# A change to a kernel

A Trainium2 kernel in raw Bass. Each change is traced through the code before it is run; then its result is given, and at the end why.

## The inputs

From the reference program:

~~~python
kernel_name = 'mk_adj_preln_d4_adj_r2_88bc3b'
~~~

The reference program's inputs, by name, type and shape:

~~~text
x: float32 [1354, 512]
adj: float32 [1354, 1354]
L1_gnn_adj_scaling_factor: float32 []
L1_gnn_weight: float32 [512, 512]
L1_gnn_wgt_alpha: float32 []
L1_gnn_act_alpha: float32 []
L1_gnn_act_alpha2: float32 []
L2_gnn_W1: float32 [512, 64]
L2_gnn_W2: float32 [64, 64]
L2_gnn_W3: float32 [512, 64]
L2_gnn_U1_0: float32 [512, 512]
L2_gnn_U1_1: float32 [512, 512]
L2_gnn_U2_0: float32 [512, 512]
L2_gnn_U2_1: float32 [512, 512]
L2_gnn_gamma: float32 [512]
L2_gnn_beta: float32 [512]
L3_gnn_W: float32 [8, 512, 64]
L3_gnn_a1: float32 [8, 64]
L3_gnn_a2: float32 [8, 64]
L3_gnn_W1: float32 [256, 512]
L3_gnn_b1: float32 [256]
L3_gnn_W2: float32 [128, 256]
L3_gnn_b2: float32 [128]
L3_gnn_W3: float32 [256, 128]
L3_gnn_b3: float32 [256]
L3_gnn_W4: float32 [512, 256]
L3_gnn_b4: float32 [512]
~~~

## The kernel

This version passes the check below. Parts that the changes do not touch are left out, as marked.

~~~python
import concourse.bass as bass
from concourse import mybir
F32 = mybir.dt.float32
BF16 = mybir.dt.bfloat16
ALU = mybir.AluOpType
ACT = mybir.ActivationFunctionType
AX_X = mybir.AxisListType.X
N, D, P = 1354, 512, 128
NT = -(-N // P)
NP = NT * P
DC = D // P
HEADS, HD, ATTN = 8, 64, 64
# ... lines 13 to 16 left out
LEAD_ROWS = ((range(0, 2), range(9, NT)),) * 2
OWN_ROWS = range(2, 9)
# ... lines 19 to 21 left out
EPS = 1e-5
EARLY = 7
FAR = -1.0e30
ALPHA = 0.2
def build(nc, ins, out, spill, rows_dram):
    sem_names = """
# ... lines 28 to 30 left out
        p2_added p3_product p3_added p4_product p4_added q_a q_b xi_ready xi_turned xi_copied
        sup_done sup_a sup_b sup_c q_ready q_staged logits nmax exp_done pt_turned pt_copied
        att_done ln_stats ln_affine ln_tile pads_ready h3_ready h3_turned h3_copied g0_done g1_done qk_done
# ... lines 34 to 47 stand in the diff
    def region(words):
        at[0] += words
        assert at[0] <= WORDS, at[0]
        return at[0] - words
    def view(off, words):
        return arena[:, off:off + words]
    def nodes(off):
        return view(off, NT * D).rearrange("p (t d) -> p t d", d=D)
    oF = [region(NT * D) for _ in range(4)]
    F = [nodes(o) for o in oF]
# ... lines 58 to 60 left out
    oU = region(4224) + 128
    scratch0 = view(oE + NT * N, N // 2).bitcast(BF16)
    U = view(oU, 2 * DC * D).rearrange("p (u c d) -> p u c d", u=2, c=DC)
    oST = region(2 * NP)
    ST = [view(oST + b * NP, NP) for b in range(2)]
    STk = [s.rearrange("p (k n) -> p k n", n=P) for s in ST]
    oPT = region(2 * NP)
    PT = [view(oPT + b * NP, NP) for b in range(2)]
    QKT = view(region(NP), NP)
    oXA = region(2 * D)
    XA = [view(oXA + b * D, D) for b in range(2)]
    oHT = region(2 * D)
    HT = [view(oHT + b * D, D) for b in range(2)]
    HTc = [h.rearrange("p (c n) -> p c n", n=P) for h in HT]
    ones = view(region(P), P)
    oL = region(3 * NT * HEADS)
# ... lines 77 to 89 stand in the diff
    OWN_SCRATCH = [ps[:, 1536:1536 + N], scratch0]
    ACT_SCRATCH = [view(oHT + 704 * i, N // 2).bitcast(BF16) for i in range(2)]
    bound, signs, base = deg, rsum, rad
    def bank(i, w=512):
        return ps[:, i * 512:i * 512 + w]
# ... lines 95 to 103 left out
    stats = view(oQS, 6 * NT).rearrange("p (t s) -> p t s", s=6)
# ... lines 105 to 107 left out
    q16 = view(oE + 11 * NP // 2, NT * D // 2).bitcast(BF16).rearrange("p (t d) -> p t d", d=D)
    mean_var = view(oQS + 80, 2 * NT).rearrange("p (t j) -> p t j", j=2)
    SPLIT_AT = (3, 5, 7)
# ... lines 111 to 131 stand in the diff
    BY_POOL = [k for k in range(NT) if k not in BY_VECTOR]
    HEAD_BANKS = 5
    low = ps[:, 5 * 512:5 * 512 + N]
    sums = QKT[:, 0:N]
    heads2 = view(oE + 4 * NP, N)
# ... lines 137 to 144 stand in the diff
    c1 = view(oC + 300, NT * HEADS).rearrange("p (t h) -> p t h", h=HEADS)
    c2 = view(oC + 400, NT * HEADS).rearrange("p (t h) -> p t h", h=HEADS)
    abc = view(oC + 500, NT * 16).rearrange("p (t j) -> p t j", j=16)
# ... lines 148 to 156 left out
    def tiles(body, after_two=None):
        def run(e):
            body(0, 0, 0)
            body(1, 1, 0)
            if after_two:
                after_two()
            with e.Fori(1, NT // 2) as p:
                body(2 * p, 0, p)
                body(2 * p + 1, 1, p)
            body(NT - 1, 0, NT // 2)
        return run
    def two_back(e, sem, t, base=0):
        if not isinstance(t, int) or t >= 2:
            e.wait_ge(sem, t + (base - 1))
# ... lines 171 to 176 stand in the diff
        return 2.0 ** -min(r + 1, ROUNDS)
    def col(c, t):
        return c[:, bass.ds(t, 1)]
    def end_stage(e, i):
        e.drain().then_inc(stage[i], 1)
        e.wait_ge(stage[i], 5)
    TURNED = ([58, 60, 86, 88, 91, 94], [58, 60, 87, 90, 92, 95])
# ... lines 184 to 186 left out
    G0_KEPT = [4, 6, 7, 9, 11, 12, 14, 16, 17, 19, 21]
    G1_KEPT = [5, 7, 8, 10, 12, 13, 15, 17, 18, 20, 21]
# ... lines 189 to 194 stand in the diff
    MOVES = TRIALS - PAIR
    block = nc.Block()
    with block:
        @block.sync
        def _(e):
            def at_block(t, b):
                e.dma_start(ST[b], ins["adjT_blocks"][bass.ds(t, 1), :, :].rearrange("o p n -> (o p) n")).then_inc(S[f"at{b}_in"], 16)
            def split_block(t):
                if t >= 2:
                    e.wait_ge(S["a_rest"], t - 1)
                e.dma_start(PT[t % 2], ins["adjT_blocks"][t:t + 1, :, :].rearrange("o p n -> (o p) n")).then_inc(S[f"row{t % 2}_in"], 16)
            def load_at_blocks(used, first=0):
                for t in range(first, NT):
                    two_back(e, S[used], t)
                    at_block(t, t % 2)
# ... lines 210 to 215 stand in the diff
                if t >= 2:
                    e.wait_ge(S["deg_done"], t - 1)
                    e.wait_ge(S["rsum_done"], t - 1)
                e.dma_start(ST[b], ins["adj_rows"][t * P:(t + 1) * P, :]).then_inc(S[f"row{b}_in"], 16)
                e.dma_start(PT[b], ins["adjT_rows"][t * P:(t + 1) * P, :]).then_inc(S[f"row{b}_in"], 16)
            e.dma_start(scal[:, 0:5], ins["scalars"]).then_inc(S["scal_in"], 16)
            e.dma_start(w_raw.rearrange("p (c d) -> p c d", d=D), ins["L1_gnn_weight"].rearrange("(c p) d -> p c d", p=P)).then_inc(S["w_in"], 16)
# ... lines 223 to 233 left out
            e.dma_start(U[:, 0], ins["L2_gnn_U1_0"].rearrange("(c p) d -> p c d", p=P)).then_inc(S["u_in"], 16)
            e.dma_start(U[:, 1], ins["L2_gnn_U1_1"].rearrange("(c p) d -> p c d", p=P)).then_inc(S["u_in"], 16)
            e.wait_ge(S["p1_product"], NT)
            at_block(0, 0)
# ... lines 238 to 244 stand in the diff
            e.wait_ge(S["g1_done"], NT)
            e.dma_start(U[:, 0], ins["L2_gnn_U2_0"].rearrange("(c p) d -> p c d", p=P)).then_inc(S["u_in"], 16)
            e.dma_start(U[:, 1], ins["L2_gnn_U2_1"].rearrange("(c p) d -> p c d", p=P)).then_inc(S["u_in"], 16)
            e.wait_ge(S["att_done"], NT)
            load_at_blocks("p4_product")
# ... lines 250 to 275 stand in the diff
            def load_ab(h, b):
                for i in range(2):
                    e.dma_start(AB[b][i], rows_dram[bass.ds(h + 8 + 8 * i, 1), 0:N].to_broadcast([P, N])).then_inc(S[f"ab{b}_in"], 16)
            load_ab(0, 0)
            load_ab(1, 1)
            end_stage(e, 10)
            def inverse_rows(pair):
                mine = rows_dram[2 * pair:2 * pair + 2, :]
                e.wait_ge(S["head_kept"], 12 * (pair + 1))
                for u in range(2):
                    e.dma_start(mine[u:u + 1, :], QKT[u * HD:u * HD + 1, :]).then_inc(S["sums_out"], 16)
                e.wait_ge(S["sums_out"], 48 * pair + 32)
                e.dma_start(by_node, mine.rearrange("u (p k) -> p u k", k=NT)).then_inc(S["sums_in"], 16)
# ... lines 289 to 293 left out
                for u in range(2):
                    e.dma_start(inv[u * HD:(u + 1) * HD, :], mine[u:u + 1, 0:N].to_broadcast([HD, N])).then_inc(S["inv_in"], 16)
# ... lines 296 to 304 left out
            e.dma_start(m4, ins["M4"].rearrange("(c p) m -> p c m", p=P)).then_inc(S["mlp_in"], 16)
            e.dma_start(b4b, ins["b4_b"]).then_inc(S["mlp_in"], 16)
            e.dma_start(bcols[:, 0:5], ins["bcols"]).then_inc(S["mlp_in"], 16)
# ... lines 308 to 312 left out
            e.dma_start(out[full * P:N, :], F[0][0:N - full * P, full, :]).then_inc(S["out_stored"], 16)
            e.wait_ge(S["out_stored"], 48)
        @block.gpsimd
        def _(e):
# ... lines 317 to 327 stand in the diff
                e.memset(QS[b][0:ATTN, :], 0.0).then_inc(S["pads_ready"], 1)
            ops = [0]
            def step(ins_):
                ops[0] += 1
                ins_.then_inc(S["ctl"], 1)
                e.wait_ge(S["ctl"], ops[0])
            for s in range(2):
                e.wait_ge(S["exp_done"], NT * (s + 1))
                for g, rows in enumerate(LEAD_ROWS[s]):
# ... lines 337 to 340 left out
                    for j in range(TRIALS):
                        c = slice(rows[j % PAIR], rows[j % PAIR] + 1)
                        n = TRIALS * (2 * s + g) + j
# ... lines 344 to 355 stand in the diff
                    e.wait_ge(S["t_ready"], h * len(BY_POOL) + (i + 1))
                    e.tensor_tensor(out=TP[k % 4], in0=TP[k % 4], in1=maskT[:, k, 0:N], op=ALU.add).then_inc(S["t_masked"], 1)
        @block.scalar
        def _(e):
            roots = [0]
            def root_of(width_, first=0):
                roots[0] += 1
                e.wait_ge(S["sqrt_in"], roots[0])
                e.activation(root[:, first:first + width_], rad[:, first:first + width_], ACT.Sqrt).then_inc(S["sqrt_out"], 1)
            e.wait_ge(S["w12_done"], 1)
            e.activation(WQK[:, :, 0:ATTN], ps[:, 7 * 512:7 * 512 + DC * ATTN].rearrange("p (c m) -> p c m", m=ATTN), ACT.Copy).then_inc(S["w12_kept"], 1)
            def norm_relu(ready, i):
                e.wait_ge(S["ln_affine"], i + 1)
# ... lines 369 to 463 left out
            def move(s, g, j):
                t = LEAD_ROWS[s][g][j % PAIR]
                e.wait_ge(S["verdict"], TRIALS * (2 * s + g) + j + 1)
                e.activation(mid[:, t:t + 1], ge[:, t:t + 1], ACT.Identity, scale=width(j // PAIR + 1),
                             bias=mid[:, t:t + 1]).then_inc(S["lead_moved"], 1)
# ... lines 469 to 481 left out
            def turned(s, t):
                e.wait_ge(S["pt_turned"], NT * s + t + 1)
                if s or t >= 2:
                    e.wait_ge(S["att_done"], NT * s + t - 1)
                e.activation(ST[t % 2], ps[:, 0:NP], ACT.Copy).then_inc(S["pt_copied"], 1)
# ... lines 487 to 495 left out
            def scores(t):
                e.wait_ge(S["qk2_done"], t + 1)
                e.activation(QKT[:, t * P:(t + 1) * P], bank(6 + t % 2, P), ACT.Copy).then_inc(S["qk2_kept"], 1)
# ... lines 499 to 526 left out
            def visit_second(slot):
                for t in range(NT):
                    if XU_KEPT[t] == slot:
                        keep_xu(t)
                    if G2_KEPT[t] == slot:
# ... lines 532 to 537 stand in the diff
            lead(0, 1, visit_first)
# ... lines 539 to 547 left out
            stage_q(1, 0, 0)
# ... lines 549 to 583 stand in the diff
            end_stage(e, 10)
            def head(h):
# ... lines 586 to 588 left out
                e.activation(WS[b][:, :, b * HD:(b + 1) * HD], Wh[:, :, h * HD:(h + 1) * HD], ACT.Copy).then_inc(S["wh_staged"], 1)
# ... lines 590 to 627 left out
        def _(e):
            chain = [0]
            roots = [0]
            def link(ins_):
                chain[0] += 1
                ins_.then_inc(S["link"], 1)
                e.wait_ge(S["link"], chain[0])
            def ts(out_, in_, s1, s2, op0, op1=None):
                if op1 is None:
                    return e.tensor_scalar(out_, in_, s1, None, op0)
                return e.tensor_scalar(out_, in_, s1, s2, op0, op1)
# ... lines 639 to 647 left out
            def layer_norm_stats(src):
                def body(t, b, p):
                    e.bn_stats(out=stats[:, t, :], in_=src[:, t, :]).then_inc(S["ln_stats"], 1)
                return body
            def layer_norm_columns(i):
                e.wait_ge(S["ln_stats"], NT * (i + 1))
                me, se, mo, so = (stats[:, :, j] for j in (1, 2, 4, 5))
                link(e.tensor_tensor(out=lt[0], in0=me, in1=mo, op=ALU.add))
                link(e.tensor_tensor(out=lt[1], in0=me, in1=mo, op=ALU.subtract))
                link(e.tensor_tensor(out=lt[1], in0=lt[1], in1=lt[1], op=ALU.mult))
                link(e.tensor_tensor(out=lt[2], in0=se, in1=so, op=ALU.add))
                link(ts(lt[2], lt[2], 1.0 / D, EPS, ALU.mult, ALU.add))
                e.scalar_tensor_tensor(out=rad, in0=lt[1], scalar=0.25, in1=lt[2], op0=ALU.mult, op1=ALU.add).then_inc(S["sqrt_in"], 1)
                inverse_root(NT, lna)
                e.scalar_tensor_tensor(out=lnb, in0=lt[0], scalar=-0.5, in1=lna, op0=ALU.mult, op1=ALU.mult).then_inc(S["ln_affine"], 1)
# ... lines 663 to 695 left out
                e.tensor_scalar(col(rad, t), col(deg, t), 1e-30, None, ALU.max).then_inc(S["sqrt_in"], 1)
# ... lines 697 to 828 left out
            def add_p3(t):
                e.wait_ge(S["p3_product"], t + 1)
                e.wait_ge(S["g0_kept"], t + 1)
                e.scalar_tensor_tensor(out=F[2][:, t, :], in0=bank(6 + t % 2), scalar=rinv[:, t:t + 1], in1=F[2][:, t, :],
                                       op0=ALU.mult, op1=ALU.add).then_inc(S["p3_added"], 1)
            def add_p4(t):
                e.wait_ge(S["p4_product"], t + 1)
                e.wait_ge(S["xu_kept"], t + 1)
                e.scalar_tensor_tensor(out=F[0][:, t, :], in0=bank(6 + t % 2), scalar=rinv[:, t:t + 1], in1=F[0][:, t, :],
                                       op0=ALU.mult, op1=ALU.add).then_inc(S["p4_added"], 1)
            def add_attention(t):
                e.wait_ge(S["att_done"], NT + t + 1)
                e.wait_ge(S["rk_ready"], NT + t + 1)
                e.scalar_tensor_tensor(out=F[0][:, t, :], in0=bank(6 + t % 2), scalar=rk[:, t:t + 1], in1=F[0][:, t, :],
# ... lines 843 to 848 stand in the diff
                    e.wait_ge(S["pt_turned"], n - 1)
                Et, Pt, sc = E[:, t, :], PT[b][:, 0:N], ps[:, 1536:1536 + N + 1]
                e.scalar_tensor_tensor(out=Pt, in0=Et, scalar=col(hi, t), in1=Et, op0=ALU.is_gt, op1=ALU.mult,
                                       accum_out=col(Fm, t)).then_inc(S["pick0"], 1)
                e.wait_ge(S["pick0"], n + 1)
                e.tensor_tensor(out=Rem[b], in0=col(tau, t), in1=col(Fm, t), op=ALU.subtract).then_inc(S["pick1"], 1)
                e.scalar_tensor_tensor(out=Et, in0=Et, scalar=col(lo, t), in1=Et, op0=in_bracket, op1=ALU.mult).then_inc(S["pick1"], 1)
                e.wait_ge(S["pick1"], 2 * n + 2)
                e.tensor_tensor_scan(sc[:, 1:N + 1], Et, Pt, 0.0, ALU.add, ALU.subtract).then_inc(S["pick2"], 1)
                e.wait_ge(S["pick2"], n + 1)
                e.scalar_tensor_tensor(out=Et, in0=sc[:, 0:N], scalar=Rem[b], in1=Et, op0=ALU.is_lt, op1=ALU.mult).then_inc(S["pick3"], 1)
                e.wait_ge(S["pick3"], n + 1)
                e.scalar_tensor_tensor(out=Pt, in0=Pt, scalar=1.0, in1=Et, op0=ALU.mult, op1=ALU.max,
                                       accum_out=col(kept, t)).then_inc(S["keep_ready"], 1)
                e.wait_ge(S["keep_ready"], n + 1)
                e.reciprocal(col(rk, t), col(kept, t)).then_inc(S["rk_ready"], 1)
            def select_rows(s, rows):
                link(e.memset(ps[:, 1536:1537], 0.0))
                for t in rows:
# ... lines 868 to 873 stand in the diff
                begin_own(OWN_ROWS)
                for r in range(ROUNDS):
# ... lines 876 to 879 left out
                    if r == FIRST_PICK - 1:
                        end_lead(s, 0)
                        for i, t in enumerate(LEAD_ROWS[s][0]):
                            select_rows(s, (t,))
# ... lines 884 to 946 stand in the diff
            link(e.tensor_tensor(out=c1, in0=Dm, in1=es, op=ALU.add))
            link(e.scalar_tensor_tensor(out=c2, in0=c1, scalar=ALPHA, in1=c1, op0=ALU.mult, op1=ALU.max))
            link(e.tensor_tensor(out=abc[:, :, 0:8], in0=es, in1=c2, op=ALU.subtract))
# ... lines 950 to 955 stand in the diff
                e.reciprocal(by_node, by_node).then_inc(S["inverses"], 1)
# ... lines 957 to 960 left out
            def divide_last(pair):
                e.wait_ge(S["head_kept"], 12 * (pair + 1))
                e.reciprocal(sums, sums).then_inc(S["inverses"], 1)
# ... lines 964 to 971 left out
            def elu(pair):
                e.wait_ge(S["ev_exp"], pair + 1)
                dst = encT[:, pair, 0:N]
                e.scalar_tensor_tensor(out=dst, in0=neg, scalar=-1.0, in1=heads2, op0=ALU.add, op1=ALU.max).then_inc(S["enc_ready"], 1)
            def head(h):
# ... lines 977 to 982 left out
                for k in range(NT):
# ... lines 984 to 986 left out
                    if k - 1 in BY_VECTOR:
                        n = BY_VECTOR.index(k - 1) + 1
                        e.wait_ge(S["t_own"], h * len(BY_VECTOR) + n)
                        T = TP[(k - 1) % 4]
# ... lines 991 to 1007 left out
        def _(e):
# ... lines 1009 to 1092 left out
            def project(acc, turned, weights):
                for c in range(DC):
                    last = e.matmul(acc, turned[:, c, :], weights[:, c, :], start=(c == 0), stop=(c == DC - 1))
                return last
            def turn(acc, tile):
                for c in range(DC):
                    last = e.transpose(acc[:, c * P:(c + 1) * P], tile[:, c * P:(c + 1) * P], ident)
                return last
# ... lines 1101 to 1130 left out
            def turn_pt(n, b):
                e.wait_ge(S["keep_ready"], n + 1)
                if n:
                    e.wait_ge(S["pt_copied"], n)
                for k in range(NT):
                    last = e.transpose(ps[:, k * P:(k + 1) * P], PT[b][:, k * P:(k + 1) * P], ident)
                last.then_inc(S["pt_turned"], 1)
            def turn_xa(t):
                e.wait_ge(S["xa_ready"], t + 1)
                turn(bank(6 + t % 2), XA[t % 2]).then_inc(S["xa_turned"], 1)
# ... lines 1141 to 1146 stand in the diff
                if t >= 2:
                    e.wait_ge(S["z_added" if s else "qk2_kept"], t - 1)
# ... lines 1149 to 1160 stand in the diff
            e.wait_ge(S["u_in"], 32)
            for t in range(NT):
# ... lines 1163 to 1166 left out
                project(bank((6, 0)[t % 2]), XT(t), U[:, 0]).then_inc(S["g0_done"], 1)
                if t >= 2:
                    e.wait_ge(S["g1_kept"], t - 1)
                project(bank((7, 1)[t % 2]), XT(t), U[:, 1]).then_inc(S["g1_done"], 1)
# ... lines 1171 to 1184 left out
            for t in range(NT):
# ... lines 1186 to 1195 left out
                project(bank(2), XT(t), U[:, 1]).then_inc(S["g2_done"], 1)
            e.wait_ge(S["p4_added"], NT)
            e.wait_ge(S["g2_kept"], NT)
# ... lines 1199 to 1220 stand in the diff
            last.then_inc(S["ab_turned"], 1)
            end_stage(e, 10)
# ... lines 1223 to 1266 left out
def kernel(**inputs):
# ... lines 1268 to 1272 left out
    adj = np.pad(g["adj"], ((0, NP - N), (0, NP - N)))
    adjT = np.ascontiguousarray(adj.T)
# ... lines 1275 to 1280 stand in the diff
        "adjT_rows": adjT,
        "adjT_blocks": np.ascontiguousarray(adjT.reshape(NT, P, NT, P).transpose(2, 1, 0, 3)).reshape(NT, P, NP),
# ... lines 1283 to 1285 left out
        "L2_gnn_W2": g["L2_gnn_W2"], "L2_gnn_W3": g["L2_gnn_W3"],
        "L2_gnn_U1_0": g["L2_gnn_U1_0"], "L2_gnn_U1_1": g["L2_gnn_U1_1"],
# ... lines 1288 to 1294 stand in the diff
        "bcols": np.ascontiguousarray(np.concatenate([g["L3_gnn_b1"].reshape(2, P), g["L3_gnn_b2"].reshape(1, P),
                                                      g["L3_gnn_b3"].reshape(2, P)]).T),
    }
    nc = bacc.Bacc("TRN2", target_bir_lowering=False, num_devices=1)
    ins = {n: nc.dram_tensor(n, a.shape, mb.dt.from_np(a.dtype), kind="ExternalInput").ap() for n, a in arrays.items()}
    out = nc.dram_tensor("out", [N, D], F32, kind="ExternalOutput").ap()
    spill = nc.dram_tensor("x_spill", [NP, D], F32, kind="Internal").ap()
    rows = nc.dram_tensor("score_rows", [24, NP], F32, kind="Internal").ap()
# ... lines 1303 to 1305 left out
~~~

## The check

Each version is built for the chip and then run in the instruction-level simulator with its race detector on. The run must end, and the outputs must be finite and agree with the reference within bounds. A version can fail by a data race, a semaphore race, a deadlock, NaN or inf, wrong values, a read of memory that it has not written, or a refusal by the build. The simulator fills memory that was never written with NaN and refuses most reads of bytes that still belong to an earlier tile.

## Change 1, to the kernel above

~~~diff
--- before.py
+++ after.py
@@ -34,14 +34,14 @@
         g0_kept g1_kept xa_ready xa_turned xa_copied xu_done xu_kept g2_done qk2_done qk2_kept
         search_e search_s own_mid ctl lead_mid verdict lead_moved tally act_sum rk_ready g2_kept
         z_added qk_kept u_in x_spilled pick0 pick1 pick2 pick3 keep_ready gam_in beta_in x_beta
-        y_ready y_a x3_ready x_back h4_ready h4_turned h4_copied wh_done wh_kept wh_prod scores_kept
+        x3_ready x_back h4_ready h4_turned h4_copied wh_done wh_kept wa_done wa_kept scores_done scores_kept mask_sign
         ed_turned ed_row wcat_in mask_done rows_out db0_in db1_in dmax_step dmax_kept ab_ready
         ab_turned ab_rows ab_out ab0_in ab1_in wh_staged low_ready t_ready t_own p_exp t_masked
         t_masked_own p_used h0_ready h1_ready head_kept sums_out sums_in inverses inv_in ev_b ev_c ev_exp enc_ready mlp_in
         o1_done o1_kept o2_done o2_kept o3_done o3_kept y4_done out_a out_ready out_stored
     """.split()
     S = {n: nc.alloc_semaphore(n) for n in sem_names}
-    stage = {i: nc.alloc_semaphore(f"stage{i}_ended") for i in (7, 8, 9, 10)}
+    stage = {i: nc.alloc_semaphore(f"stage{i}_ended") for i in (10,)}
     WORDS = 53208
     arena = nc.alloc_sbuf_tensor("arena", [P, WORDS], F32)
     at = [0]
@@ -77,13 +77,15 @@
     scratch1 = view(oHT + D, N // 2).bitcast(BF16)
     ident = view(region(P), P)
     identb = view(region(P // 2), P // 2).bitcast(BF16)
-    WQK = view(region(DC * P), DC * P).rearrange("p (c m) -> p c m", m=P)
+    oWQK = region(DC * P)
+    WQK = view(oWQK, DC * P).rearrange("p (c m) -> p c m", m=P)
     oQS = region(2 * P)
     QS = [view(oQS + b * P, P) for b in range(2)]
     scal = view(region(8), 8)
     cols = [view(region(NT), NT) for _ in range(18)]
     (deg, dinv, rsum, rinv, lna, lnb, rad, root, nmax, Zs, tau, lo, hi, Fm, mid, ge, kept, rk) = cols
     small = view(region(16), 16)
+    far = small[:, 15:16]
     Dst = [view(region(NT), NT) for _ in range(2)]
     Rem = [view(region(1), 1) for _ in range(2)]
     ps = nc.alloc_psum_tensor("ps", [P, 8 * 512], F32)
@@ -111,21 +113,24 @@
     BLOCKS_AT = (6, 8, 10)
     ROWS_IN = (192, 160)
     ROWS_AGAIN = (288, 240)
+    ROWS_LAST = (384, 320)
     mneg = view(oE, NT * NP // 2).bitcast(BF16).rearrange("p (t n) -> p t n", n=NP)
     maskT = view(oE + NT * NP // 2, NT * NP // 2).bitcast(BF16).rearrange("p (t n) -> p t n", n=NP)
-    gamma_b = view(oU + 3072, D)
-    beta_b = view(oU + 3584, D)
+    gamma_b = view(oU + 2048, D)
+    beta_b = view(oHT, D)
+    Wa = view(oU + 2560, DC * 16).rearrange("p (c j) -> p c j", j=16)
+    mask_raw = [QKT, view(oU + 2624, NP)]
+    WT = view(oF[2], DC * D).rearrange("p (q d) -> p q d", d=D)
+    a_heads = view(oF[2] + DC * D, 4 * DC).rearrange("p (q s u) -> p q s u", s=2, u=2)
     Wcat = view(oU, 2048).rearrange("p (c d) -> p c d", d=D)
-    a1b = view(oU + 2048, D)
-    a2b = view(oU + 2560, D)
-    Wh = F[1]
-    prod = [view(oU + 3072 + i * D, D) for i in range(2)]
-    encT = view(oF[2], DC * NP).rearrange("p (c n) -> p c n", n=NP)
+    Wh = F[2]
+    encT = view(oF[1], DC * NP).rearrange("p (c n) -> p c n", n=NP)
     AB = [[view(oF[3] + (2 * b + i) * NP, N) for i in range(2)] for b in range(2)]
     DB = [view(oF[3] + b * NP, N) for b in range(2)]
     WS = [view(oU + b * NP, NP).rearrange("p (k m) -> p k m", m=P) for b in range(2)]
-    oC = oF[2]
-    junk = [view(o + i * 704, N // 2).bitcast(BF16) for o, m in ((oST, 8), (oF[3] + 2 * NP, 4)) for i in range(m)]
+    oC = oF[3] + 3 * NP
+    junk = [view(o + i * 704, N // 2).bitcast(BF16) for o, m in ((oST, 4), (oF[3] + 2 * NP, 2), (oXA, 1), (oHT, 1), (oWQK, 1)) for i in range(m)]
+    junk.append(ps[:, 1536:1536 + N])
     TP = [view(o + b * NP, N) for o in (oST, oE) for b in range(2)]
     PP = [view(o + b * NP, N) for o in (oPT, oE + 2 * NP) for b in range(2)]
     BY_VECTOR = (3, 7)
@@ -137,8 +142,8 @@
     neg = view(oXA, N)
     inv = neg
     by_node = view(oXA + 1408, 2 * NT).rearrange("p (u k) -> p u k", u=2)
-    es = view(oC, NT * HEADS).rearrange("p (t h) -> p t h", h=HEADS)
-    ed = view(oL, NT * HEADS).rearrange("p (t h) -> p t h", h=HEADS)
+    both = view(oC, NT * 16).rearrange("p (t j) -> p t j", j=16)
+    es, ed = both[:, :, 0:HEADS], both[:, :, HEADS:16]
     ed8 = view(oL + 88, NT * HEADS).rearrange("p (t h) -> p t h", h=HEADS)
     ed2 = view(oL + 176, NT * HEADS).rearrange("p (t h) -> p t h", h=HEADS)
     Dm = view(oC + 200, NT * HEADS).rearrange("p (t h) -> p t h", h=HEADS)
@@ -171,6 +176,10 @@
     def ring_free(e, sem, h, k):
         if h * NT + k >= 4:
             e.wait_ge(sem, h * NT + k + 1 - (3 if k < 3 else 4))
+    def score_cols(first, last):
+        start = 0 if first == NT - 1 else first if first < 4 else first - 4
+        at_ = (7 if first == NT - 1 else 2) * 512 + 16 * start
+        return ps[:, at_:at_ + 16 * (last - first)]
     def head_bank(h, c):
         return bank((3 * h + c) % HEAD_BANKS)
     def width(r):
@@ -189,6 +198,8 @@
     XU_KEPT = [7, 12, 17, 22, 27, 32, 37, 42, 46, 51, 56]
     G2_KEPT = [8, 13, 18, 23, 28, 33, 38, 42, 47, 52, 57]
     TURN_LATER = (1,)
+    WA_KEPT = 70
+    LATE_TURNS = range(0, 4)
     P_ADDED = ([8, 9, 10, 11, 11, 12, 13, 14, 15], [2, 3, 4, 6, 7, 9, 11, 12, 14, 15])
     PAIR = 2
     TRIALS = ROUNDS * PAIR
@@ -210,6 +221,7 @@
             e.dma_start(w1t, ins["W1T"]).then_inc(S["attn_w_in"], 16)
             e.dma_start(w2, ins["L2_gnn_W2"]).then_inc(S["attn_w_in"], 16)
             e.dma_start(WQK[:, :, ATTN:], ins["L2_gnn_W3"].rearrange("(c p) m -> p c m", p=P)).then_inc(S["attn_w_in"], 16)
+            e.dma_start(beta_b, ins["beta_b"]).then_inc(S["beta_in"], 16)
             e.dma_start(F[0], ins["x"].rearrange("(t p) d -> p t d", p=P)).then_inc(S["x_in"], 16)
             for t in range(NT):
                 b = t % 2
@@ -238,7 +250,7 @@
             at_block(1, 1)
             for t in range(2 + len(BLOCKS_AT), NT):
                 split_block(t)
-            e.wait_ge(S["p2_added"], NT)
+            e.wait_ge(S["x_beta"], NT)
             e.dma_start(spill.rearrange("(t p) d -> p t d", p=P), F[0]).then_inc(S["x_spilled"], 16)
             load_at_blocks("p3_product", 2)
             e.wait_ge(S["g0_done"], NT)
@@ -250,26 +262,31 @@
             e.wait_ge(S["xu_done"], NT)
             e.wait_ge(S["g2_done"], NT)
             e.dma_start(gamma_b, ins["gamma_b"]).then_inc(S["gam_in"], 16)
-            e.dma_start(beta_b, ins["beta_b"]).then_inc(S["beta_in"], 16)
             e.dma_start(F[1], spill.rearrange("(t p) d -> p t d", p=P)).then_inc(S["x_back"], 16)
+            e.wait_ge(S["p4_product"], NT)
+            e.dma_start(WT, ins["WT"].rearrange("p (q d) -> p q d", d=D)).then_inc(S["wcat_in"], 16)
+            e.dma_start(a_heads, ins["a_heads"].rearrange("p (q s u) -> p q s u", s=2, u=2)).then_inc(S["wcat_in"], 16)
             e.dma_start(Wcat, ins["Wcat"].rearrange("(c p) m -> p c m", p=P)).then_inc(S["wcat_in"], 16)
-            e.dma_start(a1b, ins["a1_b"]).then_inc(S["wcat_in"], 16)
-            e.dma_start(a2b, ins["a2_b"]).then_inc(S["wcat_in"], 16)
-            end_stage(e, 7)
-            def mask_rows(t, b, p):
-                two_back(e, S["mask_done"], t)
-                e.dma_start(ST[b], ins["adj_rows"][bass.ds(t * P, P), :]).then_inc(S[f"row{b}_in"], 16)
-                e.dma_start(PT[b], ins["adjT_rows"][bass.ds(t * P, P), :]).then_inc(S[f"row{b}_in"], 16)
-            tiles(mask_rows, lambda: end_stage(e, 8))(e)
-            end_stage(e, 9)
+            for t in range(NT):
+                two_back(e, S["mask_sign"], t)
+                e.dma_start(mask_raw[t % 2], ins["adj_rows"][t * P:(t + 1) * P, :]).then_inc(S[f"row{t % 2}_in"], 16)
+            e.wait_ge(S["pt_turned"], 2 * NT)
+            def load_mask_t(t):
+                if t >= 2:
+                    e.wait_ge(S["mask_sign"], NT + t - 1)
+                e.dma_start(PT[t % 2], ins["adjT_rows"][t * P:(t + 1) * P, :]).then_inc(S[f"row{t % 2}_in"], 16)
+            load_mask_t(0)
+            load_mask_t(1)
+            e.wait_ge(S["ed_row"], 1)
             e.dma_start(rows_dram[0:8, :], QKT[0:8, :]).then_inc(S["rows_out"], 16)
             e.wait_ge(S["rows_out"], 16)
             for b in range(2):
                 e.dma_start(DB[b], rows_dram[b:b + 1, 0:N].to_broadcast([P, N])).then_inc(S[f"db{b}_in"], 16)
-            with e.Fori(1, HEADS // 2) as p:
-                for b in range(2):
-                    e.wait_ge(S["dmax_kept"], 2 * p + b - 1)
-                    e.dma_start(DB[b], rows_dram[bass.ds(2 * p + b, 1), 0:N].to_broadcast([P, N])).then_inc(S[f"db{b}_in"], 16)
+            for h in range(2, HEADS):
+                for t in range(2 + 4 * (h - 2), min(2 + 4 * (h - 1), NT)):
+                    load_mask_t(t)
+                e.wait_ge(S["dmax_kept"], h - 1)
+                e.dma_start(DB[h % 2], rows_dram[h:h + 1, 0:N].to_broadcast([P, N])).then_inc(S[f"db{h % 2}_in"], 16)
             e.wait_ge(S["ab_rows"], 1)
             e.dma_start(rows_dram[8:24, :], QKT[0:16, :]).then_inc(S["ab_out"], 16)
             e.wait_ge(S["ab_out"], 16)
@@ -317,11 +334,16 @@
             e.memset(ident, 0.0).then_inc(S["const_id0"], 1)
             e.memset(identb, 0.0).then_inc(S["const_id0"], 1)
             e.memset(ones, 1.0).then_inc(S["const_id0"], 1)
+            e.memset(far, FAR).then_inc(S["const_id0"], 1)
             e.wait_ge(S["const_id0"], 3)
             e.affine_select(out=ident, in_=ident, compare_op=ALU.not_equal, fill=1.0, base=0,
                             pattern=[[-1, P]], channel_multiplier=1).then_inc(S["const_ready"], 1)
             e.affine_select(out=identb, in_=identb, compare_op=ALU.not_equal, fill=1.0, base=0,
                             pattern=[[-1, P]], channel_multiplier=1).then_inc(S["const_ready"], 1)
+            e.wait_ge(S["beta_in"], 16)
+            for t in range(NT):
+                e.wait_ge(S["h3_ready"], t + 1)
+                e.tensor_tensor(out=F[0][:, t, :], in0=F[0][:, t, :], in1=beta_b, op=ALU.add).then_inc(S["x_beta"], 1)
             e.wait_ge(S["ln_tile"], 2 * NT)
             for b in range(2):
                 e.memset(PT[b][:, N:NP], 0.0).then_inc(S["pads_ready"], 1)
@@ -344,12 +366,7 @@
                         e.wait_ge(S["act_sum"], 2 * n + 1)
                         step(e.tensor_scalar(ge[:, c], signs[:, c], float(N), mid[:, c], ALU.add, ALU.mult))
                         e.tensor_scalar(Fm[:, c], ge[:, c], 0.5, tau[:, c], ALU.mult, ALU.add).then_inc(S["tally"], 1)
-            e.wait_ge(S["beta_in"], 16)
-            e.wait_ge(S["x_back"], 16)
-            for t in range(NT):
-                e.tensor_tensor(out=F[1][:, t, :], in0=F[1][:, t, :], in1=beta_b, op=ALU.add).then_inc(S["x_beta"], 1)
-            for i in (7, 8, 9, 10):
-                end_stage(e, i)
+            end_stage(e, 10)
             e.memset(encT[:, :, N:NP], 0.0)
             for h in range(HEADS):
                 for i, k in enumerate(BY_POOL):
@@ -532,6 +549,9 @@
                         keep_g2(t)
                 if slot in TURNED[1]:
                     turned(1, TURNED[1].index(slot))
+                if slot == WA_KEPT:
+                    e.wait_ge(S["wa_done"], 1)
+                    e.activation(Wa.rearrange("p c j -> p (c j)"), ps[:, 0:DC * 16], ACT.Copy).then_inc(S["wa_kept"], 1)
             stage_q(0, 0, 0)
             tiles(softmax(0))(e)
             lead(0, 0, visit_first)
@@ -549,35 +569,84 @@
             tiles(softmax(1))(e)
             lead(1, 0, visit_second)
             lead(1, 1, visit_second)
-            for t in range(len(TURNED[1]), NT):
-                turned(1, t)
-            end_stage(e, 7)
-            root_of(NT)
-            e.wait_ge(S["ln_affine"], 2)
-            def y_norm(t, b, p):
-                two_back(e, S["x3_ready"], t)
-                e.activation(XA[b], F[0][:, t, :], ACT.Identity, scale=col(lna, t), bias=col(lnb, t)).then_inc(S["y_ready"], 1)
-            tiles(y_norm)(e)
-            end_stage(e, 8)
-            root_of(NT)
-            e.wait_ge(S["ln_affine"], 3)
-            def h4(t, b):
-                two_back(e, S["h4_turned"], t)
-                e.activation(XA[b], F[0][:, t, :], ACT.Relu, scale=col(lna, t), bias=col(lnb, t)).then_inc(S["h4_ready"], 1)
-            def keep_wh(t, b, p):
+            def mask_signs(t):
+                e.wait_ge(S[f"row{t % 2}_in"], ROWS_AGAIN[t % 2] + 16 * (t // 2 + 1))
+                e.wait_ge(S["keep_ready"], NT + (704 * (t + 1) - 1) // N + 1)
+                e.activation(mneg[:, t, :], mask_raw[t % 2], ACT.Sign).then_inc(S["mask_sign"], 1)
+            def mask_far(t):
+                e.wait_ge(S["mask_sign"], t + 1)
+                e.activation(mneg[:, t, :], mneg[:, t, :], ACT.Identity, scale=-FAR, bias=far).then_inc(S["mask_done"], 1)
+            def mask_t_signs(t):
+                e.wait_ge(S[f"row{t % 2}_in"], ROWS_LAST[t % 2] + 16 * (t // 2 + 1))
+                e.wait_ge(S["keep_ready"], 2 * NT)
+                e.activation(maskT[:, t, :], PT[t % 2], ACT.Sign).then_inc(S["mask_sign"], 1)
+            def mask_t_far(t):
+                e.wait_ge(S["mask_sign"], NT + t + 1)
+                e.activation(maskT[:, t, :], maskT[:, t, :], ACT.Identity, scale=-FAR, bias=far).then_inc(S["mask_done"], 1)
+            def masks(first, last):
+                mask_signs(first)
+                for t in range(first + 1, last):
+                    mask_signs(t)
+                    mask_far(t - 1)
+                mask_far(last - 1)
+            def h4(group, first, last):
+                e.wait_ge(S["ln_affine"], group + 2)
+                for t in range(first, last):
+                    e.activation(F[1][:, t, :], F[0][:, t, :], ACT.Relu, scale=col(lna, t), bias=col(lnb, t)).then_inc(S["h4_ready"], 1)
+            def keep_h4(t):
                 e.wait_ge(S["h4_turned"], t + 1)
-                two_back(e, S["wh_done"], t)
-                e.activation(HT[b], bank(2 + b), ACT.Copy).then_inc(S["h4_copied"], 1)
-                if not isinstance(t, int) or t < NT - 1:
-                    h4(t + 1, 1 - b)
+                e.activation(F[1][:, t, :], bank(t % 2), ACT.Copy).then_inc(S["h4_copied"], 1)
+            def keep_scores(first, last):
+                e.wait_ge(S["scores_done"], last)
+                e.activation(both[:, first:last, :].rearrange("p t j -> p (t j)"), score_cols(first, last), ACT.Copy).then_inc(S["scores_kept"], 1)
+            def keep_wh(t):
                 e.wait_ge(S["wh_done"], t + 1)
-                e.activation(Wh[:, t, :], bank(b), ACT.Copy).then_inc(S["wh_kept"], 1)
-            h4(0, 0)
-            tiles(keep_wh)(e)
+                e.activation(Wh[:, t, :], bank(t % 2), ACT.Copy).then_inc(S["wh_kept"], 1)
+            masks(0, 4)
+            turned(1, 6)
+            root_of(4, 0)
+            masks(4, 7)
+            turned(1, 7)
+            masks(7, 10)
+            turned(1, 8)
+            root_of(4, 0)
+            root_of(3, 4)
+            masks(10, NT)
+            turned(1, 9)
+            h4(0, 0, 4)
+            for t in LATE_TURNS:
+                keep_h4(t)
+            keep_scores(0, 4)
+            turned(1, 10)
+            root_of(3, 4)
+            root_of(2, 7)
+            h4(1, 4, 7)
+            root_of(2, 7)
+            root_of(1, 9)
+            h4(2, 7, 9)
+            keep_h4(4)
+            keep_h4(5)
+            keep_h4(6)
+            root_of(1, 9)
+            keep_h4(7)
+            root_of(1, 10)
+            h4(3, 9, 10)
+            keep_h4(8)
+            root_of(1, 10)
+            keep_h4(9)
+            keep_scores(4, 10)
+            h4(4, 10, NT)
+            keep_h4(10)
+            keep_scores(10, NT)
             e.wait_ge(S["ed_turned"], 1)
-            e.activation(QKT[0:8, :], ps[0:8, 4 * 512:4 * 512 + NP], ACT.Copy).then_inc(S["ed_row"], 1)
-            e.wait_ge(S["ed_row"], 1)
-            end_stage(e, 9)
+            e.activation(QKT[0:8, :], ps[0:8, 1536:1536 + NP], ACT.Copy).then_inc(S["ed_row"], 1)
+            mask_t_signs(0)
+            for t in range(1, NT):
+                mask_t_signs(t)
+                keep_wh(t - 1)
+                mask_t_far(t - 1)
+            keep_wh(NT - 1)
+            mask_t_far(NT - 1)
             e.wait_ge(S["ab_turned"], 1)
             e.wait_ge(S["rows_out"], 16)
             e.activation(QKT[0:16, :], ps[0:16, 0:NP], ACT.Copy).then_inc(S["ab_rows"], 1)
@@ -843,6 +912,46 @@
                                        op0=ALU.mult, op1=ALU.add).then_inc(S["z_added"], 1)
                 e.wait_ge(S["z_added"], t + 1)
                 layer_norm_stats(F[0])(t, t % 2, 0)
+            def mark(ins_):
+                chain[0] += 1
+                ins_.then_inc(S["link"], 1)
+            def variances(first, last):
+                for t in range(first, last):
+                    mark(e.bn_aggr(out=mean_var[:, t, :], in_=stats[:, t, :]))
+                e.wait_ge(S["link"], chain[0])
+                ts(rad[:, first:last], mean_var[:, first:last, 1], 0.25, 0.25 * EPS, ALU.mult, ALU.add).then_inc(S["sqrt_in"], 1)
+            def inverse_deviations(first, last):
+                r, q, dst = root[:, first:last], rad[:, first:last], lna[:, first:last]
+                roots[0] += 1
+                e.wait_ge(S["sqrt_out"], roots[0])
+                link(e.reciprocal(dst, r))
+                link(e.tensor_tensor(out=dst, in0=dst, in1=q, op=ALU.mult))
+                link(e.tensor_tensor(out=dst, in0=dst, in1=r, op=ALU.add))
+                link(e.reciprocal(dst, dst))
+            def y_begin(first, last):
+                e.wait_ge(S["ln_stats"], NT + last)
+                variances(first, last)
+            def y_end(first, last):
+                inverse_deviations(first, last)
+                e.wait_ge(S["gam_in"], 16)
+                for t in range(first, last):
+                    mark(e.scalar_tensor_tensor(out=F[0][:, t, :], in0=F[0][:, t, :], scalar=mean_var[:, t, 0:1], in1=gamma_b,
+                                                op0=ALU.subtract, op1=ALU.mult))
+                e.wait_ge(S["link"], chain[0])
+                e.wait_ge(S["x_back"], 16)
+                for t in range(first, last):
+                    e.scalar_tensor_tensor(out=F[0][:, t, :], in0=F[0][:, t, :], scalar=col(lna, t), in1=F[1][:, t, :],
+                                           op0=ALU.mult, op1=ALU.add).then_inc(S["x3_ready"], 1)
+            def x3_begin(first, last):
+                e.wait_ge(S["x3_ready"], last)
+                for t in range(first, last):
+                    mark(e.bn_stats(out=stats[:, t, :], in_=F[0][:, t, :]))
+                e.wait_ge(S["link"], chain[0])
+                variances(first, last)
+            def x3_end(first, last):
+                inverse_deviations(first, last)
+                e.scalar_tensor_tensor(out=lnb[:, first:last], in0=mean_var[:, first:last, 0], scalar=-1.0, in1=lna[:, first:last],
+                                       op0=ALU.mult, op1=ALU.mult).then_inc(S["ln_affine"], 1)
             def select(s, t, b, in_bracket):
                 n = NT * s + t
                 if n >= 2:
@@ -868,6 +977,17 @@
                     select(s, t, t % 2, ALU.is_ge if t in LEAD_ROWS[s][0] or t in LEAD_ROWS[s][1] else ALU.is_gt)
                     if s and t >= 2:
                         add_attention(t - 2)
+            def at_6():
+                y_begin(0, 4)
+            def at_7():
+                y_end(0, 4)
+            def at_8():
+                x3_begin(0, 4)
+                y_begin(4, 7)
+            def at_9():
+                x3_end(0, 4)
+                y_end(4, 7)
+            FINISH_Y = {6: at_6, 7: at_7, 8: at_8, 9: at_9}
             for s, add_p in enumerate((add_p3, add_p4)):
                 tiles(row_max(s))(e)
                 e.wait_ge(S["exp_done"], NT * (s + 1))
@@ -884,63 +1004,47 @@
                             if i >= 2 + len(P_ADDED[s]) - NT:
                                 add_p(NT - 2 + i)
                 end_own(OWN_ROWS)
-                select_rows(s, OWN_ROWS)
+                for t in OWN_ROWS:
+                    select_rows(s, (t,))
+                    if s and t in FINISH_Y:
+                        FINISH_Y[t]()
                 end_lead(s, 1)
-                select_rows(s, LEAD_ROWS[s][1])
-            add_attention(NT - 2)
-            add_attention(NT - 1)
-            end_stage(e, 7)
-            layer_norm_columns(1)
-            e.wait_ge(S["gam_in"], 16)
-            def finish_y(t, b, p):
-                e.wait_ge(S["y_ready"], t + 1)
-                e.tensor_tensor(out=XA[b], in0=XA[b], in1=gamma_b, op=ALU.mult).then_inc(S["y_a"], 1)
-                e.wait_ge(S["y_a"], t + 1)
-                e.wait_ge(S["x_beta"], t + 1)
-                e.tensor_tensor(out=F[0][:, t, :], in0=XA[b], in1=F[1][:, t, :], op=ALU.add).then_inc(S["x3_ready"], 1)
-                e.wait_ge(S["x3_ready"], t + 1)
-                layer_norm_stats(F[0])(t, b, p)
-            tiles(finish_y)(e)
-            end_stage(e, 8)
-            layer_norm_columns(2)
-            e.wait_ge(S["wcat_in"], 48)
-            def scores(t, b, p):
-                e.wait_ge(S["wh_kept"], t + 1)
-                if not isinstance(t, int) or t >= 1:
-                    e.wait_ge(S["scores_kept"], 2 * t)
-                for i, ab in enumerate((a1b, a2b)):
-                    e.tensor_tensor(out=prod[i], in0=Wh[:, t, :], in1=ab, op=ALU.mult).then_inc(S["wh_prod"], 1)
-                for i, dst in enumerate((es[:, t, :], ed[:, t, :])):
-                    e.wait_ge(S["wh_prod"], 2 * t + i + 1)
-                    e.tensor_reduce(out=dst, in_=prod[i].rearrange("p (h d) -> p h d", d=HD), op=ALU.add, axis=AX_X).then_inc(S["scores_kept"], 1)
-                e.wait_ge(S[f"row{b}_in"], 32 * (p + 1) + ROWS_AGAIN[b])
-                ts(mneg[:, t, :], ST[b], 0.0, FAR, ALU.is_le, ALU.mult)
-                ts(maskT[:, t, :], PT[b], 0.0, FAR, ALU.is_le, ALU.mult).then_inc(S["mask_done"], 1)
-            tiles(scores)(e)
-            e.wait_ge(S["scores_kept"], 2 * NT)
-            e.wait_ge(S["wh_done"], NT)
-            for b in range(2):
-                link(e.memset(WS[b][:, :, (1 - b) * HD:(2 - b) * HD], 1.0))
-            end_stage(e, 9)
-            def dmax(b):
+                for t in LEAD_ROWS[s][1]:
+                    select_rows(s, (t,))
+                    if s and t in FINISH_Y:
+                        FINISH_Y[t]()
+            x3_begin(4, 7)
+            y_begin(7, 9)
+            x3_end(4, 7)
+            y_end(7, 9)
+            x3_begin(7, 9)
+            add_attention(9)
+            y_begin(9, 10)
+            x3_end(7, 9)
+            y_end(9, 10)
+            x3_begin(9, 10)
+            add_attention(10)
+            y_begin(10, NT)
+            x3_end(9, 10)
+            y_end(10, NT)
+            x3_begin(10, NT)
+            x3_end(10, NT)
+            def dmax(b, h):
                 for t in range(NT):
-                    e.tensor_tensor_reduce(out=junk[t], in0=DB[b], in1=mneg[:, t, 0:N], scale=1.0, scalar=4 * FAR,
+                    if isinstance(h, int) and h == 0:
+                        e.wait_ge(S["mask_done"], t + 1)
+                    if t >= len(junk):
+                        e.wait_ge(S["dmax_step"], NT * h + (t - len(junk) + 1))
+                    e.tensor_tensor_reduce(out=junk[t % len(junk)], in0=DB[b], in1=mneg[:, t, 0:N], scale=1.0, scalar=4 * FAR,
                                            op0=ALU.add, op1=ALU.max, accum_out=Dst[b][:, t:t + 1]).then_inc(S["dmax_step"], 1)
             def keep_dmax(h, b):
                 e.wait_ge(S["dmax_step"], NT * (h + 1))
-                e.tensor_copy(Dm[:, :, bass.ds(h, 1)].rearrange("p t o -> p (t o)"), Dst[b]).then_inc(S["dmax_kept"], 1)
-            e.wait_ge(S["db0_in"], 16)
-            dmax(0)
-            with e.Fori(1, HEADS // 2) as p:
-                e.wait_ge(S["db1_in"], 16 * p)
-                keep_dmax(2 * p - 2, 0)
-                dmax(1)
-                e.wait_ge(S["db0_in"], 16 * p + 16)
-                keep_dmax(2 * p - 1, 1)
-                dmax(0)
-            e.wait_ge(S["db1_in"], 16 * (HEADS // 2))
-            keep_dmax(HEADS - 2, 0)
-            dmax(1)
+                e.tensor_copy(Dm[:, :, h], Dst[b]).then_inc(S["dmax_kept"], 1)
+            for h in range(HEADS):
+                e.wait_ge(S[f"db{h % 2}_in"], 16 * (h // 2 + 1))
+                if h:
+                    keep_dmax(h - 1, (h - 1) % 2)
+                dmax(h % 2, h)
             keep_dmax(HEADS - 1, 1)
             e.wait_ge(S["dmax_kept"], HEADS)
             link(e.scalar_tensor_tensor(out=Dm, in0=Dm, scalar=0.5 * FAR, in1=Dm, op0=ALU.is_gt, op1=ALU.mult))
@@ -950,6 +1054,9 @@
             link(e.scalar_tensor_tensor(out=abc[:, :, 8:16], in0=es, scalar=ALPHA, in1=c2, op0=ALU.mult, op1=ALU.subtract))
             link(ts(ed8, ed, 1.0 - ALPHA, None, ALU.mult))
             ts(ed2, ed, ALPHA, None, ALU.mult).then_inc(S["ab_ready"], 1)
+            e.wait_ge(S["wh_done"], NT)
+            for b in range(2):
+                link(e.memset(WS[b][:, :, (1 - b) * HD:(2 - b) * HD], 1.0))
             end_stage(e, 10)
             def invert(pair):
                 e.wait_ge(S["sums_in"], 16 * (pair + 1))
@@ -1141,6 +1248,35 @@
             def project_qk(t):
                 e.wait_ge(S["xa_copied"], t + 1)
                 project(bank(6 + t % 2, P), WQK, XT(t)).then_inc(S["qk2_done"], 1)
+            def project_scores():
+                e.wait_ge(S["wcat_in"], 48)
+                e.wait_ge(S["pt_copied"], NT + 2)
+                for c in range(DC):
+                    weights = ps[:, 16 * c:16 * c + 16].rearrange("p (s h) -> p s h", s=2)
+                    for q in range(4):
+                        last = e.matmul(weights[:, :, 2 * q:2 * q + 2], WT[:, q, c * P:(c + 1) * P], a_heads[:, q], start=True, stop=True)
+                last.then_inc(S["wa_done"], 1)
+                e.wait_ge(S["wa_kept"], 1)
+            def turn_h4(t):
+                e.wait_ge(S["h4_ready"], t + 1)
+                two_back(e, S["h4_copied"], t)
+                turn(bank(t % 2), F[1][:, t, :]).then_inc(S["h4_turned"], 1)
+            def h4T(t):
+                return F[1][:, t, :].rearrange("p (c n) -> p c n", n=P)
+            def score(t):
+                e.wait_ge(S["h4_copied"], t + 1)
+                if t == NT - 1:
+                    e.wait_ge(S["z_added"], NT - 1)
+                project(score_cols(t, t + 1), h4T(t), Wa).then_inc(S["scores_done"], 1)
+            def score_tiles(rows):
+                for t in rows:
+                    turn_h4(t)
+                    if t > rows[0]:
+                        score(t - 1)
+                score(rows[-1])
+            def turn_ed(t):
+                e.wait_ge(S["scores_kept"], 1 + (t >= 4) + (t >= 10))
+                return e.transpose(ps[0:8, 1536 + t * P:1536 + (t + 1) * P], ed[:, t, :], ident)
             def attention(s, t):
                 n, b = NT * s + t, t % 2
                 e.wait_ge(S["pt_copied"], n + 1)
@@ -1149,12 +1285,19 @@
                 for k in range(NT):
                     if s == 0 and t and k == 3:
                         turn_xa(t - 1)
+                    if s and k == 6 and t == NT - 2:
+                        score_tiles(LATE_TURNS)
+                    if s and k == 6 and t == NT - 2:
+                        e.wait_ge(S["h4_copied"], len(LATE_TURNS))
+                        e.wait_ge(S["scores_kept"], 1)
                     if k == 6 and t < NT - 1 and t not in TURN_LATER:
                         turn_pt(n + 1, 1 - b)
                     if s == 0 and t and k == 9:
                         project_qk(t - 1)
                     last = e.matmul(bank(6 + b), STk[b][:, k, :], (F[1], F[3])[s][:, k, :], start=(k == 0), stop=(k == NT - 1))
                 last.then_inc(S["att_done"], 1)
+                if s and t in TURN_LATER:
+                    project_scores()
                 if t in TURN_LATER:
                     turn_pt(n + 1, 1 - b)
             tiles(logits(0))(e)
@@ -1199,22 +1342,19 @@
             turn_pt(NT, 0)
             for t in range(NT):
                 attention(1, t)
-            end_stage(e, 7)
-            end_stage(e, 8)
-            e.wait_ge(S["wcat_in"], 48)
-            def wh(t, b, p):
-                e.wait_ge(S["h4_ready"], t + 1)
-                two_back(e, S["h4_copied"], t)
-                turn(bank(2 + b), XA[b]).then_inc(S["h4_turned"], 1)
-                e.wait_ge(S["h4_copied"], t + 1)
+            for t in range(LATE_TURNS[-1] + 1, NT):
+                turn_h4(t)
+                if t - 1 not in LATE_TURNS:
+                    score(t - 1)
+            e.wait_ge(S["keep_ready"], 2 * NT)
+            for t in range(NT - 1):
+                turn_ed(t)
+            score(NT - 1)
+            turn_ed(NT - 1).then_inc(S["ed_turned"], 1)
+            for t in range(NT):
                 two_back(e, S["wh_kept"], t)
-                project(bank(b), HTc[b], Wcat).then_inc(S["wh_done"], 1)
-            tiles(wh)(e)
-            e.wait_ge(S["scores_kept"], 2 * NT)
-            for t in range(NT):
-                last = e.transpose(ps[0:8, 4 * 512 + t * P:4 * 512 + (t + 1) * P], ed[:, t, :], ident)
-            last.then_inc(S["ed_turned"], 1)
-            end_stage(e, 9)
+                project(bank(t % 2), h4T(t), Wcat).then_inc(S["wh_done"], 1)
+            e.wait_ge(S["wh_kept"], NT)
             e.wait_ge(S["ab_ready"], 1)
             for t in range(NT):
                 last = e.transpose(ps[0:16, t * P:(t + 1) * P], abc[:, t, :], ident)
@@ -1275,6 +1415,10 @@
     broad = lambda v: np.ascontiguousarray(np.broadcast_to(v.reshape(1, -1), (P, v.size)))
     scalars = np.stack([g["L1_gnn_adj_scaling_factor"], g["L1_gnn_wgt_alpha"], g["L1_gnn_act_alpha"],
                         g["L1_gnn_act_alpha2"], g["L1_gnn_act_alpha2"]])
+    a_heads = np.zeros((2, HD, 4, 2, 2), np.float32)
+    for i, a in enumerate((g["L3_gnn_a1"], g["L3_gnn_a2"])):
+        for u in range(2):
+            a_heads[u, :, :, i, u] = a.reshape(4, 2, HD)[:, u].T
     arrays = {
         "x": np.pad(g["x"], ((0, NP - N), (0, 0))),
         "adj_rows": adj,
@@ -1288,7 +1432,8 @@
         "L2_gnn_U2_0": g["L2_gnn_U2_0"], "L2_gnn_U2_1": g["L2_gnn_U2_1"],
         "gamma_b": broad(g["L2_gnn_gamma"]), "beta_b": broad(g["L2_gnn_beta"]),
         "Wcat": np.ascontiguousarray(g["L3_gnn_W"].transpose(1, 0, 2)).reshape(D, HEADS * HD),
-        "a1_b": broad(g["L3_gnn_a1"]), "a2_b": broad(g["L3_gnn_a2"]),
+        "WT": np.ascontiguousarray(g["L3_gnn_W"].reshape(4, 2, D, HD).transpose(1, 3, 0, 2)).reshape(P, 4 * D),
+        "a_heads": a_heads.reshape(P, 16),
         "M1": np.ascontiguousarray(g["L3_gnn_W1"].T), "M2": np.ascontiguousarray(g["L3_gnn_W2"].T),
         "M3": np.ascontiguousarray(g["L3_gnn_W3"].T), "M4": np.ascontiguousarray(g["L3_gnn_W4"].T),
         "b4_b": broad(g["L3_gnn_b4"]),
~~~

### Trace

1. The hunks, in order.
 - Semaphores are renamed, and stages 7, 8 and 9 are gone.
 - `oWQK` is named, and `far = small[:, 15:16]` is added.
 - The layout changes: `gamma_b`, `beta_b`, `Wa`, `mask_raw`, `WT`, `a_heads`; `Wh` becomes F[2] and `encT` F[1]. `oC` becomes `oF[3] + 3 * NP`, and `junk` has ten slots.
 - `both` holds es and ed; `score_cols` uses banks 2 and 7.
 - Sync: early beta load, spill gated by `x_beta`, WT/a_heads/Wcat loads, mask rows, mask transposes, DB rows.
 - Pool: `far` memset, and beta added to F[0].
 - ACT: `wa_kept`, masks by Sign and Identity, grouped roots, h4 in F[1], score and Wh copies.
 - DVE: grouped LayerNorm, unrolled dmax, late WS memset.
 - PE: `project_scores`, h4 turns inside attention(1, 9), scores, ed turns, wh.
 - Host: `WT` and `a_heads`.

2. Sizes. D=512, NT=11, NP=1408, so each F region is 5632 words. In U, Wcat takes 0..2048, gamma 2048..2560, Wa 2560..2624 and mask_raw[1] 2624..4032, all below 4096. WT takes 2048 words of F[2] and a_heads 16 more. The junk at oWQK needs 677 words against 512, so 165 spill into oQS, whose `stats` and `mean_var` are no longer read by then.

3. `far`. Four memsets now raise const_id0, and the wait is for 3. Does affine_select lack a producer? It reads ident and identb, the first two memsets. Far is read by ACT only in `mask_far`, after many later Pool increments (`tally` traffic). The full count 4 is never awaited, which leaves only a small doubt.

4. Mask arithmetic. Sign gives 1 or 0. `scale=-FAR, bias=far` gives 1e30 - 1e30 = 0 for an edge and -1e30 otherwise, which matches the old `is_le` times FAR. mneg tile 3 covers words 2112..2815 of E, rows 0 to 2, and the wait is NT + 3. Tile 10 ends at 7743, row 5, and the wait is NT + 6. maskT waits 2*NT. These hold.

5. Roots, counted on both sides. DVE asks: y(0,4), x3(0,4), y(4,7), x3(4,7), y(7,9), x3(7,9), y(9), x3(9), y(10), x3(10). ACT serves (4,0), (4,0), (3,4), (3,4), (2,7), (2,7), (1,9), (1,9), (1,10), (1,10). The order matches. y_begin(0,4) at select 6 wants ln_stats NT+4, and add_attention(4) has already run. y_begin(4,7) at 8 follows add_attention(6).

6. Could the cross-waits lock? Before its first late root, ACT runs masks(0,4) and turned(1,6). That turn needs select 6, which precedes at_7's wait. The x3(0,4) root follows turned(1,8), and select 8 precedes at_8. turned(1,9) needs select 9, which precedes at_9. h4(0) needs ln_affine 2 from x3_end(0,4) in at_9, whose roots come earlier on ACT. PE in attention(1, 9) stops at k=6 for h4_ready, and select(1, 10) waits only for pt_turned 20, reached by tile 8. No cycle appears.

7. PSUM. turn_h4 uses banks 0 and 1. score_cols(0..3) uses bank 2 columns 0..63, and the next turn_pt writes banks 0 to 2 after `scores_kept` 1. score(10) uses bank 7 after z_added 10. turn_ed uses banks 3 to 5 after keep_ready 2*NT. project_scores waits pt_copied NT+2, and turn_pt(13) follows wa_kept. ACT slot 70 lies between TURNED slots 60 and 86. These close.

8. Moved `oC`. Who else owns oF[3]+4224 onward? AB[1][1] does, but it is loaded after `ab_out`, when abc has been transposed. Before that, F[3] is the moving operand of the second attention: `(F[1], F[3])[s][:, k, :]`. Tile k of F[3] covers words 512k..512k+511, so word 4224 is tile 8, column 128.

9. When is `both` first written? ACT runs `for t in LATE_TURNS: keep_h4(t)`, then `keep_scores(0, 4)`, before `turned(1, 10)`. Tiles 0..3 of `both` are 64 words, 4224..4287, which is F[3] tile 8, columns 128..191, on all partitions.

10. What does PE read afterwards? In attention(1, 9), at k == 6, it runs `score_tiles(LATE_TURNS)` and then `e.wait_ge(S["scores_kept"], 1)`. It goes on with k=6..10, and k=8 reads F[3][:, 8, :] with columns 128..191 now holding es/ed scores. attention(1, 10) reads the same damaged tile. Earlier attentions read it before the score matmuls, so they are clean.

11. Is this a race? The earlier k=8 reads precede the scores_done increment, PE matmuls completing in program order as the Trainium skill's TensorE page states. The later reads follow the scores_kept wait. Everything is ordered, so the detector stays quiet, and the values are finite but foreign. Every node of block 8 kept by rows of tiles 9 and 10 adds a wrong value in 64 columns. Then z, the LayerNorm, h4, Wh and the graph attention carry it onward. Later groups (4..10) are written after all attention matmuls.

12. Remaining places. `ed` leaves oL for oC and is overwritten by AB[1][1] later. ed8 and ed2 stay at oL, and whether head() reads ed itself is left out. WT over F[2] waits p4_product; the P4 operand line is left out. beta_b lies in HT from the start until the x_beta adds. The early HT users are left out, so nothing can be concluded there. mask_raw[0] is QKT, and its second logits loop is left out. WS memset waits wh_done NT, after the last Wcat and Wa reads. Junk slot reuse waits `dmax_step`. h4 writes F[1] after x3 has read x_back, through ln_affine.

13. Weighing. Synchronisation and space appear sound on the printed lines. The certain defect is that `both` overwrites F[3] tile 8 before the last two attention tiles read it, on every schedule. The damage touches 64 of 512 columns for 202 real rows and a fraction of their weight, so only a loose bound might hide it. The forecast is finite wrong values.

Verdict before the run: it gives wrong values (chance of passing: 36 in 100).

### Result

The version deadlocked.

~~~text
DeadlockException: Deadlock detected!
simulate(): machine quiescent with 22 timeline(s) still parked — deadlock:
  core 0 I-1160: parked on SemWait { wait: SyncWait { sync_type: semaphore, id: 253, ant_name: Some("stage10_ended"), wait_mode: sem_ge_imm, wait_value: Some(5), wait_reg: None }, receive_overhead_ns: 35 }
  core 0 I-224: parked on SemWait { wait: SyncWait { sync_type: semaphore, id: 209, ant_name: Some("ed_row"), wait_mode: sem_ge_imm, wait_value: Some(1), wait_reg: None }, receive_overhead_ns: 0 }
  core 0 I-4031: parked on SemWait { wait: SyncWait { sync_type: semaphore, id: 205, ant_name: Some("scores_done"), wait_mode: sem_ge_imm, wait_value: Some(10), wait_reg: None }, receive_overhead_ns: 8 }
[cut]
~~~

## Trying a fix

I-4031 waits for `scores_done` 10; this is `keep_scores(4, 10)` on ACT, which stands before `h4(4, 10, NT)`. Scores 0 to 3 come from `score_tiles`; PE's later loop issues `turn_h4(t)` before `score(t - 1)`. The tenth score, `score(9)`, therefore follows `turn_h4(10)`, which waits for `h4_ready` 11, raised only by that later `h4`. ACT and PE wait on each other; the `ed_row` and `stage10_ended` waits are downstream. Step 6 stopped short of this. Swapping the two ACT calls breaks the circle and keeps PE's overlap. Behind it stands the overwrite of steps 8 to 10: `both` must not be written before `att_done` 2*NT. Scores 0 to 3 can wait in PSUM columns 1408 to 1471, past the words `turn_pt` writes.

~~~diff
--- before.py
+++ after.py
@@ -179,5 +179,5 @@
     def score_cols(first, last):
         start = 0 if first == NT - 1 else first if first < 4 else first - 4
-        at_ = (7 if first == NT - 1 else 2) * 512 + 16 * start
+        at_ = (7 * 512 if first == NT - 1 else NP if first < 4 else 2 * 512) + 16 * start
         return ps[:, at_:at_ + 16 * (last - first)]
     def head_bank(h, c):
@@ -617,8 +617,9 @@
             for t in LATE_TURNS:
                 keep_h4(t)
-            keep_scores(0, 4)
             turned(1, 10)
             root_of(3, 4)
             root_of(2, 7)
+            e.wait_ge(S["att_done"], 2 * NT)
+            keep_scores(0, 4)
             h4(1, 4, 7)
             root_of(2, 7)
@@ -635,6 +636,6 @@
             root_of(1, 10)
             keep_h4(9)
+            h4(4, 10, NT)
             keep_scores(4, 10)
-            h4(4, 10, NT)
             keep_h4(10)
             keep_scores(10, NT)
@@ -1290,5 +1291,4 @@
                     if s and k == 6 and t == NT - 2:
                         e.wait_ge(S["h4_copied"], len(LATE_TURNS))
-                        e.wait_ge(S["scores_kept"], 1)
                     if k == 6 and t < NT - 1 and t not in TURN_LATER:
                         turn_pt(n + 1, 1 - b)
~~~

`h4_ready` 11 now precedes the wait for ten scores, so PE reaches `score(9)`. Scores 0 to 3 reach `both` only after the last read of F[3]; `turn_pt` in the same bank clears bits there but not their data. The new `att_done` wait needs `turned(1, 10)`, issued earlier on ACT, and no later root. The remaining risk is a left-out line, such as an early user of HT or F[2], so passing is likely but not sure. Chance of passing: 77 in 100.

The patched version produced NaN or inf.

~~~text
NonfiniteError: arena has 54 nonfinite elements, 1.9176136363636365%
~~~

### A second try, on top of the first

The deadlock is gone; the run now reaches a fault that it hid. 54 elements at 1.9176 percent give 2816, which is 128 times 2*NT, the size of `by_node`, and 54 is NP - N. `inverse_rows` sends rows 0 and 64 of QKT over all NP words; the head sums, named `sums`, span N. Row 0 has a tail from `ab_rows`, which writes rows 0 to 15. Row 64 keeps what came before: formerly query scores, now `mask_raw[0]`, which the change placed on QKT and which the host pads with zeros. `e.reciprocal(by_node, by_node)` most likely turns those 54 zeros into inf. Row 64 needs a nonzero tail. DVE can write it after the masks, as `dmax` waits for `mask_done` 11, and before `ab_ready` and the stage barrier.

~~~diff
--- before.py
+++ after.py
@@ -1049,4 +1049,5 @@
             keep_dmax(HEADS - 1, 1)
             e.wait_ge(S["dmax_kept"], HEADS)
+            link(e.memset(QKT[HD:P, N:NP], 1.0))
             link(e.scalar_tensor_tensor(out=Dm, in0=Dm, scalar=0.5 * FAR, in1=Dm, op0=ALU.is_gt, op1=ALU.mult))
             link(e.tensor_tensor(out=c1, in0=Dm, in1=es, op=ALU.add))
~~~

The tail of row 64 holds 1.0, so its reciprocal is finite; `inv` loads only the first N columns, so these values reach no result. The memset follows the last Sign read of QKT through `mask_done`, and partitions 64 to 127 lie apart from the rows that ACT and the DMA use. `link` and stage 10 order it before `inverse_rows`. A left-out use of QKT, or wrong values not yet compared, remains possible. Chance of passing: 84 in 100.

The patched version passed the check.

The run confirms that the three changes together pass; the patched version was not run on a chip. It cures the deadlock. The memset only quiets the check: on the printed lines the inverses of the tail reach no result, with or without it. Moving the score copy and its columns was not tested alone. That move gives up `h4(1, 4, 7)` running beside `attention(1, 10)`. "apart from the rows that ACT and the DMA use" is false: `inverse_rows` reads row 64, after stage 10. "formerly query scores" is false too: `scores(t)` keeps the `WQK` projection that `project_qk` made. The memset could also stand beside DVE's WS memsets.

## Why change 1 failed

The deciding rule is that in-order queues make a cycle when each engine waits for an instruction queued behind the other's wait. The Trainium skill's TensorE page lets only weight loads move ahead, and calls ScalarE strict FIFO. Before the change, ScalarE issued the next tile's `h4(t + 1, 1 - b)` ahead of its `wh_done` wait, and no wait in that loop spanned a group of tiles. A chip would hang too (not run): the skill's page on debugging hangs lists unsatisfiable semaphore waits as a cause.

The second rule is that a buffer's unused tail holds whatever its last writer left, so reusing the buffer changes what a full-width reader meets there.

The trace in hindsight. Step 6 went wrong. It says "No cycle appears" after following the roots and `attention(1, 9)`, and never ran the loop after the attentions. Step 5 counted the roots correctly, but `scores_done` got no such count. Step 13's "Synchronisation and space appear sound" falls with it, and so does its forecast of finite wrong values: the run deadlocked.

Step 12 notes that "mask_raw[0] is QKT" but asks only about the second logits loop. The printed `inverse_rows` reads that buffer over its whole width later, and this was the second fault.

Step 4 has a slip: mneg tile 3, words 2112 to 2815, overlaps E rows 1 and 2, not 0 to 2. The wait it gives is right. Step 7 has another: the second pass uses `TURNED[1]`, so slot 70 lies between 60 and 87, not 60 and 86, and the conclusion stands. Step 3 names `mask_far` as the only reader of `far`, but `mask_t_far` reads it too, later on the same engine.

The overwrite in steps 8 to 11 follows from the code. Its effect on the output was not run, since the deadlock ended the first run and the tries removed both together. The patched version does not have it, because the copy into `both` waits for the last attention tile.

To carry over. When a software-pipelined loop on one engine issues the next tile's work before the last tile's result, and another engine waits for a group of results before feeding that next tile, set both issue orders side by side at every group boundary and count the semaphore there. When a buffer gets a new use, follow its padding to every later reader of the full width.
